# A change to a kernel

A Trainium2 kernel in Tile for eight cores. Each change is traced through the code before it is run; then its result is given, and at the end why.

## The inputs

From the reference program:

~~~python
kernel_name = 'mk_adaln_d1_jaxref_r4_8ba7d6'
~~~

The reference program's inputs, by name, type and shape, before any split over the cores:

~~~text
L0_attn_x: bfloat16 [1, 4096, 256]
L0_attn_Wq: bfloat16 [256, 256]
L0_attn_Wk: bfloat16 [256, 256]
L0_attn_Wv: bfloat16 [256, 256]
L0_attn_Wo: bfloat16 [256, 256]
L0_ffn_ln_scale: bfloat16 [256]
L0_ffn_ln_bias: bfloat16 [256]
L0_ffn_attn_w: bfloat16 [256, 256]
L0_ffn_attn_b: bfloat16 [256]
L0_ffn_gate_w: bfloat16 [8, 256]
L0_ffn_w1: bfloat16 [8, 256, 1024]
L0_ffn_b1: bfloat16 [8, 1024]
L0_ffn_w2: bfloat16 [8, 1024, 256]
L0_ffn_b2: bfloat16 [8, 256]
L0_ffn_next_w: bfloat16 [256, 256]
L0_ffn_next_b: bfloat16 [256]
L0_c: bfloat16 [1, 256]
L0_wmod: bfloat16 [256, 1536]
~~~

## The kernel

This version passes the check below. Parts that the changes do not touch are left out, as marked.

~~~python
import numpy as np
import ml_dtypes
import concourse.bass as bass
from concourse import mybir
FP32 = mybir.dt.float32
BF16 = mybir.dt.bfloat16
ALU = mybir.AluOpType
ACT = mybir.ActivationFunctionType
ENG = mybir.EngineType
AX = mybir.AxisListType
SHIFT = 48.0
DEN_MAX, DEN_MIN = 1e35, 1e-31
SCALE = 0.25
S, D, H, HD = 4096, 256, 16, 16
def input_shard_spec():
    return {}
def _consts():
    bf = ml_dtypes.bfloat16
    inv = 1.0 / 10000.0 ** (np.arange(0, HD, 2, dtype=np.float64) / HD)
    ang = np.arange(S, dtype=np.float64)[:, None] * inv[None, :]
    cos = np.repeat(np.cos(ang), 2, axis=1).T
    sin = np.repeat(np.sin(ang), 2, axis=1).T
    ktab = np.tile(np.concatenate([cos, sin], 0), (4, 1)).astype(np.float32)
    qtab = np.zeros((8, 128, 2, 512), np.float32)
    for i in range(8):
        qtab[i, :, 0] = np.tile(cos[:, i::8], (8, 1))
        qtab[i, :, 1] = np.tile(sin[:, i::8], (8, 1))
# ... lines 28 to 66 left out
    units, cur, room = [], [], 512
    for kt, lo, hi in segs:
# ... lines 69 to 79 left out
UNITS_A = _pack([(kt, 16 * kt, 512) for kt in range(32)])
UNITS_B = _pack(
    [(kt, 16 * kt, 384) for kt in range(24)] + [(kt, max(384, 16 * kt), 512) for kt in range(32)]
)
def kernel(tc, ins, outs):
# ... lines 85 to 88 left out
    ktab_d = nc.inline_tensor(ktab, name="ktab_c")
# ... lines 90 to 96 left out
    pid = nc.sync.partition_id()
# ... lines 98 to 105 left out
    ):
        early_cm = tc.sbuf_pool(name="early", bufs=1)
        ep = early_cm.__enter__()
        def psm(dt=FP32):
            return ps_m.tile([128, 512 if dt == FP32 else 1024], dt, name="m", tag="m")
        perm_t = cp.tile([128, 896], BF16, name="perm_t")
        ident = perm_t[:, 768:896]
        cT = cp.tile([128, 2], BF16, name="cT")
        wk_n = ep.tile([128, 2, 256], BF16, name="wk_n", tag="wkn")
        wq_n = ep.tile([128, 2, 256], BF16, name="wq_n", tag="wqn")
        wv_n = ep.tile([128, 2, 256], BF16, name="wv_n", tag="wvn")
        wmod = ep.tile([128, 2, 1536], BF16, name="wmod")
        x_own = cp.tile([128, 4, 256], BF16, name="x_own")
        xc = [None] * 8
        ct = [None] * 8
        qt_t = ep.tile([128, 2, 512], FP32, name="qt_t")
        mA_t = cp.tile([128, 128], BF16, name="mA_t")
        mI_t = cp.tile([128, 18], BF16, name="mI_t")
        ei_t = cp.tile([128, 2, 128], BF16, name="ei_t")
        idf = cp.tile([128, 128], FP32, name="idf")
        w1 = cp.tile([128, 8, 2, 1024], BF16, name="w1")
        b1p = cp.tile([128, 1024], BF16, name="b1p")
        b2p = cp.tile([128, 256], BF16, name="b2p")
        nbp = cp.tile([128, 256], BF16, name="nbp")
        one0 = cp.tile([128, 128], BF16, name="one0")
        lnsc = cp.tile([128, 2], BF16, name="lnsc")
        lnbi = cp.tile([128, 2], BF16, name="lnbi")
        attb = cp.tile([128, 2], BF16, name="attb")
        def ldw(t, name, eng):
            eng.dma_start(out=t[:], in_=ins[name].rearrange("(k p) d -> p k d", p=128))
        def ldx(c, eng=nc.sync):
            xc[c] = ep.tile([128, 4, 256], BF16, name=f"x{c}", tag="x", bufs=3)
            eng.dma_start(out=xc[c][:], in_=x[512 * c : 512 * c + 512, :].rearrange("(t p) d -> p t d", p=128))
        def ldct(c):
            ct[c] = ep.tile([128, 512], FP32, name=f"ct{c}", tag="ct", bufs=2)
            nc.sync.dma_start(out=ct[c][:], in_=ktab_d[:, 512 * c : 512 * c + 512])
        wm = ins["L0_wmod"].rearrange("(k p) d -> p k d", p=128)
        nc.sync.dma_start(
            out=x_own[:],
            in_=x.rearrange("(t p i) d -> i p t d", i=8, p=128)[bass.ds(pid, 1)].rearrange("i p t d -> p (i t) d"),
        )
        ldx(0, nc.scalar)
        ldw(wk_n, "L0_attn_Wk", nc.scalar)
        nc.sync.dma_start(out=perm_t[:], in_=perm_d[:, :])
        ldw(wq_n, "L0_attn_Wq", nc.scalar)
        nc.scalar.dma_start(out=cT[:], in_=ins["L0_c"][0, :].rearrange("(k p) -> p k", p=128))
        nc.scalar.dma_start(out=wmod[:, :, 0:512], in_=wm[:, :, 0:512])
        ldct(0)
        nc.sync.dma_start(out=qt_t[:], in_=qtab_d[bass.ds(pid, 1)].rearrange("i p a n -> p (i a) n"))
        ldw(wv_n, "L0_attn_Wv", nc.sync)
        nc.sync.dma_start(out=mA_t[:], in_=mA_d[bass.ds(pid, 1)].rearrange("i p n -> p (i n)"))
        nc.sync.dma_start(out=mI_t[:], in_=mI_d[:, :])
        ldx(1)
        ldct(1)
        ldx(2)
        def late_loads():
            nc.sync.dma_start(out=wmod[:, :, 512:1536], in_=wm[:, :, 512:1536])
            nc.sync.dma_start(out=idf[:], in_=idf_d[:, :])
            nc.sync.dma_start(out=ei_t[:], in_=ei_d[:, :, :])
            nc.sync.dma_start(out=b1p[0:8, :], in_=ins["L0_ffn_b1"][:, :])
            nc.sync.dma_start(out=b2p[0:8, :], in_=ins["L0_ffn_b2"][:, :])
            nc.sync.dma_start(out=nbp[0:1, :], in_=ins["L0_ffn_next_b"].rearrange("(o d) -> o d", o=1))
            for t, n in ((lnsc, "L0_ffn_ln_scale"), (lnbi, "L0_ffn_ln_bias"), (attb, "L0_ffn_attn_b")):
                nc.sync.dma_start(out=t[:], in_=ins[n].rearrange("(k p) -> p k", p=128))
        def load_w1():
            for e in range(8):
                nc.sync.dma_start(out=w1[:, e], in_=ins["L0_ffn_w1"][e].rearrange("(k p) h -> p k h", p=128))
        nhalf = cp.tile([128, 8], FP32, name="nhalf")
        nc.gpsimd.memset(nhalf[:], -0.5)
        onec = cp.tile([128, 1], BF16, name="onec")
        nc.gpsimd.memset(onec[:], 1.0)
        zer = cp.tile([128, 128], BF16, name="zer")
        nc.gpsimd.memset(zer[:], 0.0)
        c32 = cp.tile([128, 2], FP32, name="c32")
        ex = cp.tile([128, 2], FP32, name="ex")
        sc = cp.tile([128, 2], BF16, name="sc")
        nc.gpsimd.tensor_copy(out=c32[:], in_=cT[:])
        nc.scalar.activation(out=ex[:], in_=c32[:], func=ACT.Exp, scale=-1.0)
        par = cp.tile([128, 2], FP32, name="par")
        nc.gpsimd.tensor_copy(out=par[:], in_=mI_t[:, 16:18])
        modc = cp.tile([128, 4], FP32, name="modc")
        def silu():
            nc.vector.tensor_scalar(out=ex[:], in0=ex[:], scalar1=1.0, scalar2=None, op0=ALU.add)
            nc.vector.reciprocal(out=ex[:], in_=ex[:])
            nc.vector.tensor_mul(sc[:], c32[:], ex[:])
        def mod_cols():
            mps = psm()
            for m in range(4):
                for k in range(2):
                    nc.tensor.matmul(
                        mps[:, m : m + 1], lhsT=wmod[:, k, 128 * m : 128 * m + 128], rhs=sc[:, k : k + 1],
                        start=(k == 0), stop=(k == 1),
                    )
            nc.scalar.copy(out=modc[:, 0:2], in_=mps[:, 0:2])
            nc.scalar.activation(out=modc[:, 2:4], in_=mps[:, 2:4], func=ACT.Identity, bias=1.0)
        WK = ep.tile([128, 2, 512], BF16, name="WK")
        WQA = ep.tile([128, 2, 512], BF16, name="WQA")
        WQB = ep.tile([128, 2, 512], BF16, name="WQB")
        WV = ep.tile([128, 2, 256], BF16, name="WV")
        def wprep(dst, src, po, n, banks):
            for dk in range(2):
                for hf in range(2):
                    nc.tensor.matmul(
                        banks[dk][:, hf * n : hf * n + n], lhsT=src[:, hf, 128 * dk : 128 * dk + 128],
                        rhs=perm_t[:, po : po + n], start=True, stop=True,
                    )
            for dk in range(2):
                nc.scalar.copy(out=dst[:, dk, :], in_=banks[dk][:, 0 : 2 * n])
        def sbanks():
            sp = ps_s.tile([128, 2, 512], FP32, name="sp", tag="sp")
            return [sp[:, 0, :], sp[:, 1, :]]
        def rstd(mv, nt, name, pool):
            ve = pool.tile([128, nt], FP32, name="ve_" + name, tag=f"ve{nt}")
            rs = pool.tile([128, nt], FP32, name="rs_" + name, tag=f"rs{nt}")
            nc.vector.tensor_scalar(out=ve[:], in0=mv[:, :, 1], scalar1=1e-5, scalar2=None, op0=ALU.add)
            nc.gpsimd.tensor_tensor(out=rs[:], in0=ve[:], in1=nhalf[:, 0:nt], op=ALU.pow)
            return rs
        Z = {}
        def normed(src, name, key):
            st = wp.tile([128, 4, 6], FP32, name="st_" + name, tag="st4")
            mv = wp.tile([128, 4, 2], FP32, name="mv_" + name, tag="mv4")
            for t in range(2):
                nc.vector.bn_stats(out=st[:, t, :], in_=src[:, t, :])
            yield
            for t in range(2, 4):
                nc.vector.bn_stats(out=st[:, t, :], in_=src[:, t, :])
            for t in range(4):
                nc.vector.bn_aggr(out=mv[:, t, :], in_=st[:, t, :])
            rs = rstd(mv, 4, name, wp)
            yield
            z = ep.tile([128, 4, 256], BF16, name="z_" + name, tag="z4", bufs=3)
            Z[key] = z
            for t in range(4):
                nc.vector.tensor_scalar(
                    out=z[:, t, :], in0=src[:, t, :], scalar1=mv[:, t, 0:1], scalar2=rs[:, t : t + 1],
                    op0=ALU.subtract, op1=ALU.mult,
                )
                if t % 2:
                    yield
        def step(g):
            if g is not None:
                next(g, None)
        hT = [ep.tile([128, 2, 512], BF16, name=f"hT{c}", tag=f"hT{c}") for c in range(8)]
        hTo = ep.tile([128, 2, 512], BF16, name="hTo")
        def transp(z, dst, act=False):
            ps = psm(BF16)
            for dk in range(2):
                for t in range(4):
                    nc.tensor.transpose(
                        ps[:, dk * 512 + t * 128 : dk * 512 + t * 128 + 128], z[:, t, 128 * dk : 128 * dk + 128], ident
                    )
            for dk in range(2):
                if act:
                    nc.scalar.activation(
                        out=dst[:, dk, :], in_=ps[:, dk * 512 : dk * 512 + 512], func=ACT.Identity,
                        scale=modc[:, 2 + dk : 3 + dk], bias=modc[:, dk : dk + 1],
                    )
                else:
                    nc.vector.tensor_scalar(
                        out=dst[:, dk, :], in0=ps[:, dk * 512 : dk * 512 + 512],
                        scalar1=modc[:, 2 + dk : 3 + dk], scalar2=modc[:, dk : dk + 1], op0=ALU.mult, op1=ALU.add,
                    )
        KT = [[cp.tile([128, 512], BF16, name=f"KT{G}_{c}", tag=f"KT{G}_{c}") for c in range(8)] for G in range(4)]
        QT = [cp.tile([128, 2, 512], BF16, name=f"QT{G}", tag=f"QT{G}") for G in range(4)]
        VA = [cp.tile([128, 4, 16, 17], BF16, name=f"VA{c}", tag=f"VA{c}") for c in range(8)]
        def kproj(G, c):
            ps = psm()
            for dk in range(2):
                nc.tensor.matmul(
                    ps[:], lhsT=WK[:, dk, 128 * G : 128 * G + 128], rhs=hT[c][:, dk, :], start=(dk == 0), stop=(dk == 1)
                )
            nc.vector.tensor_tensor(out=KT[G][c][:], in0=ps[:], in1=ct[c][:], op=ALU.mult)
        def vproj(c, half):
            ps = psm()
            for tt in range(2):
                t = half * 2 + tt
                for dk in range(2):
                    nc.tensor.matmul(
                        ps[:, tt * 256 : tt * 256 + 256], lhsT=hT[c][:, dk, 128 * t : 128 * t + 128], rhs=WV[:, dk, :],
                        start=(dk == 0), stop=(dk == 1),
                    )
            nc.vector.tensor_copy(
                out=VA[c][:, 2 * half : 2 * half + 2, :, 0:16],
                in_=ps[:].rearrange("p (t h d) -> p t h d", t=2, h=16),
            )
        def qproj(G):
            pa, pb = psm(), psm()
            for w, ps in ((WQA, pa), (WQB, pb)):
                for dk in range(2):
                    nc.tensor.matmul(
                        ps[:], lhsT=w[:, dk, 128 * G : 128 * G + 128], rhs=hTo[:, dk, :], start=(dk == 0), stop=(dk == 1)
                    )
            ta = ep.tile([128, 512], FP32, name="ta", tag="ta")
            tb = ep.tile([128, 512], FP32, name="tb", tag="tb")
            nc.vector.tensor_tensor(out=ta[:], in0=pa[:], in1=qt_t[:, 0, :], op=ALU.mult)
            nc.vector.tensor_tensor(out=tb[:], in0=pb[:], in1=qt_t[:, 1, :], op=ALU.mult)
            tq = ep.tile([128, 512], BF16, name="tq", tag="tq")
            nc.vector.tensor_tensor(out=tq[:], in0=ta[:], in1=tb[:], op=ALU.add)
            for k in range(2):
                nc.vector.tensor_scalar(
                    out=QT[G][:, k, :], in0=tq[:], scalar1=par[:, k : k + 1], scalar2=None, op0=ALU.mult
                )
        nc.gpsimd.memset(VA[0][:, :, :, 16:17], 1.0)
        n0, no = normed(xc[0], "x0", 0), normed(x_own, "own", "own")
        wprep(WQA, wq_n, 256, 256, sbanks())
        ob0 = [ps_o.tile([128, 512], FP32, name=f"wt{k}", tag=f"ot{k}") for k in range(2)]
        wprep(WQB, wq_n, 512, 256, ob0)
        step(no)
        step(no)
        step(n0)
        silu()
        step(no)
        step(no)
        step(n0)
        mod_cols()
        transp(Z["own"], hTo, act=True)
        wprep(WK, wk_n, 0, 256, sbanks())
        step(n0)
        step(n0)
        transp(Z[0], hT[0])
        qproj(0)
        kproj(0, 0)
        wprep(WV, wv_n, 768, 128, sbanks())
        kproj(1, 0)
        qproj(1)
        n1 = normed(xc[1], "x1", 1)
        step(n1)
        step(n1)
        for t in (b1p, b2p, nbp, one0):
            nc.gpsimd.memset(t[:], 0.0)
        nc.gpsimd.memset(one0[0:1, :], 1.0)
        for c in range(1, 8):
            nc.gpsimd.memset(VA[c][:, :, :, 16:17], 1.0)
        late_loads()
        GA = cp.tile([128, 256], FP32, name="GA")
        SB = cp.tile([128, 256], FP32, name="SB")
        CB1 = cp.tile([128, 256], FP32, name="CB1")
        GB = cp.tile([128, 256], FP32, name="GB")
        WOP = cp.tile([128, 2, 256], BF16, name="WOP")
        WA = cp.tile([128, 2, 256], BF16, name="WA")
        WN = cp.tile([128, 2, 256], BF16, name="WN")
        def bg_mod():
            scb = ep.tile([128, 2, 128], BF16, name="scb")
            nc.vector.tensor_copy(out=scb[:], in_=sc[:].unsqueeze(2).to_broadcast([128, 2, 128]))
            tmp = ep.tile([128, 2, 256], FP32, name="gtmp")
            for i, (d0, d1) in enumerate(((GA, SB), (CB1, GB))):
                ps = psm()
                for k in range(2):
                    nc.tensor.matmul(
                        ps[:], lhsT=scb[:, k, :], rhs=wmod[:, k, 512 + 512 * i : 1024 + 512 * i],
                        start=(k == 0), stop=(k == 1),
                    )
                for j, d in enumerate((d0, d1)):
                    src = ps[:, 256 * j : 256 * j + 256]
                    if d is SB:
                        nc.vector.tensor_copy(out=d[:], in_=src)
                    elif d is CB1:
                        nc.vector.tensor_scalar(out=d[:], in0=src, scalar1=1.0, scalar2=None, op0=ALU.add)
                    else:
                        nc.vector.tensor_scalar(
                            out=tmp[:, 0, :], in0=src, scalar1=0.0, scalar2=2.0, op0=ALU.is_ge, op1=ALU.mult
                        )
                        nc.vector.tensor_scalar(
                            out=tmp[:, 1, :], in0=src, scalar1=-1.0, scalar2=None, op0=ALU.mult
                        )
                        nc.vector.tensor_tensor(out=tmp[:, 1, :], in0=tmp[:, 1, :], in1=src, op=ALU.max)
                        nc.vector.tensor_scalar(
                            out=tmp[:, 1, :], in0=tmp[:, 1, :], scalar1=0.25, scalar2=None, op0=ALU.max
                        )
                        nc.vector.scalar_tensor_tensor(
                            out=d[:], in0=tmp[:, 0, :], scalar=-1.0, in1=tmp[:, 1, :], op0=ALU.add, op1=ALU.mult
                        )
                yield
        def bg_wt(dst, src, gain):
            ps = psm(BF16)
            for k in range(2):
                for hf in range(2):
                    nc.tensor.transpose(
                        ps[:, k * 256 + hf * 128 : k * 256 + hf * 128 + 128], src[:, hf, 128 * k : 128 * k + 128], ident
                    )
            for k in range(2):
                if gain is None:
                    nc.vector.tensor_copy(out=dst[:, k, :], in_=ps[:, 256 * k : 256 * k + 256])
                else:
                    nc.vector.tensor_tensor(out=dst[:, k, :], in0=ps[:, 256 * k : 256 * k + 256], in1=gain[:], op=ALU.mult)
            yield
        attb32 = cp.tile([128, 2], FP32, name="attb32")
        lnsc32 = cp.tile([128, 2], FP32, name="lnsc32")
        avg = cp.tile([128, 128], BF16, name="avg")
        nc.gpsimd.tensor_copy(out=lnsc32[:], in_=lnsc[:])
        nc.gpsimd.tensor_copy(out=attb32[:], in_=attb[:])
        nc.gpsimd.memset(avg[:], 1.0 / 256)
        def bg_wa(src):
            ps = psm(BF16)
            for k in range(2):
                for hf in range(2):
                    nc.tensor.transpose(
                        ps[:, k * 256 + hf * 128 : k * 256 + hf * 128 + 128], src[:, hf, 128 * k : 128 * k + 128], ident
                    )
            wt = ep.tile([128, 2, 256], BF16, name="wa_t")
            nc.vector.tensor_copy(out=wt[:].rearrange("p k n -> p (k n)"), in_=ps[:, 0:512])
            ws = ep.tile([128, 2, 256], BF16, name="wa_s")
            for k in range(2):
                nc.vector.tensor_scalar(
                    out=ws[:, k, :], in0=wt[:, k, :], scalar1=lnsc32[:, k : k + 1], scalar2=None, op0=ALU.mult
                )
            yield
            pm = psm()
            for k in range(2):
                nc.tensor.matmul(pm[:, 0:256], lhsT=avg[:], rhs=ws[:, k, :], start=(k == 0), stop=(k == 1))
            for m in range(2):
                for k in range(2):
                    nc.tensor.matmul(
                        pm[:, 256 + m : 257 + m], lhsT=wt[:, k, 128 * m : 128 * m + 128], rhs=lnbi[:, k : k + 1],
                        start=(k == 0), stop=(k == 1),
                    )
            for k in range(2):
                nc.vector.tensor_tensor(out=WA[:, k, :], in0=ws[:, k, :], in1=pm[:, 0:256], op=ALU.subtract)
            nc.vector.tensor_tensor(out=attb32[:], in0=attb32[:], in1=pm[:, 256:258], op=ALU.add)
            yield
        def bg_chunk(c, nx):
            transp(Z[c], hT[c])
            step(nx)
            yield
            kproj(0, c)
            step(nx)
            yield
            vproj(c, 0)
            step(nx)
            yield
            vproj(c, 1)
            step(nx)
            yield
            kproj(1, c)
            yield
        def bg_all():
            vproj(0, 0)
            step(n1)
            yield
            vproj(0, 1)
            step(n1)
            yield
            for c in range(1, 8):
                if c + 2 < 8:
                    ldx(c + 2)
                if c + 1 < 8:
                    ldct(c + 1)
                nx = normed(xc[c + 1], f"x{c + 1}", c + 1) if c + 1 < 8 else None
                yield from bg_chunk(c, nx)
            ldct(0)
            load_w1()
            for G in (2, 3):
                qproj(G)
                yield
                kproj(G, 0)
                yield
        def bg_b():
            wo_n = ep.tile([128, 2, 256], BF16, name="wo_n", tag="wkn")
            wa_n = ep.tile([128, 2, 256], BF16, name="wa_n", tag="wqn")
            wn_n = ep.tile([128, 2, 256], BF16, name="wn_n", tag="wvn")
            ldw(wo_n, "L0_attn_Wo", nc.sync)
            ldw(wa_n, "L0_ffn_attn_w", nc.sync)
            ldw(wn_n, "L0_ffn_next_w", nc.sync)
            for c in range(1, 8):
                if c == 1:
                    ldct(1)
                if c < 7:
                    ldct(c + 1)
                for G in (2, 3):
                    kproj(G, c)
                    yield 1
                if c == 1:
                    for _ in bg_mod():
                        yield 1
                if c == 2:
                    for _ in bg_wt(WOP, wo_n, GA):
                        yield 1
                    for _ in bg_wa(wa_n):
                        yield 1
            for _ in bg_wt(WN, wn_n, None):
                yield 1
            early_cm.__exit__(None, None, None)
            late_cm = tc.sbuf_pool(name="late", bufs=1, reuse_waits="tile")
            lp = late_cm.__enter__()
            late.append(late_cm)
            late.append(lp)
            w2 = lp.tile([128, 8, 8, 256], BF16, name="w2")
            late.append(w2)
            for e in range(8):
                nc.sync.dma_start(out=w2[:, e], in_=ins["L0_ffn_w2"][e].rearrange("(k p) d -> p k d", p=128))
            ready.append(1)
        late = []
        ready = []
        OD = [cp.tile([128, 512], FP32, name=f"OD{G}", tag=f"OD{G}") for G in range(4)]
        bgq = []
        clock = [0]
        def add_bg(g):
            bgq.append([0, g])
        def bg():
            for ent in bgq:
                if ent[0] <= clock[0]:
                    try:
                        d = next(ent[1])
                        ent[0] = clock[0] + (d or 0)
                        return True
                    except StopIteration:
                        bgq.remove(ent)
                        return bg()
            return False
        def scores(unit, G, pr):
            sp = ps_s.tile([128, 2, 512], FP32, name="sp", tag="sp")
            off = 0
            offs = []
            for kt, lo, hi in unit:
                n = hi - lo
                c, kk = kt // 4, kt % 4
                diag = lo == 16 * kt
                for hh in range(2):
                    r = slice(64 * hh, 64 * hh + 64)
                    nc.tensor.matmul(
                        sp[:, hh, off : off + n], lhsT=KT[G][c][r, 128 * kk : 128 * kk + 128], rhs=QT[G][r, pr, lo:hi],
                        start=True, stop=not diag, skip_group_check=True,
                    )
                if diag:
                    for hh in range(2):
                        r = slice(64 * hh, 64 * hh + 64)
                        nc.tensor.matmul(
                            sp[:, hh, off : off + 16], lhsT=mA_t[r, :], rhs=mI_t[r, 0:16],
                            start=False, stop=True, skip_group_check=True,
                        )
                offs.append((kt, off, lo, hi))
                off += n
            pt = pp.tile([128, 2, 512], BF16, name="pt", tag="pt")
            nc.scalar.activation(out=pt[:, :, 0:off], in_=sp[:, :, 0:off], func=ACT.Exp, scale=SCALE, bias=-SHIFT)
            return (G, pr, offs, pt)
        def pv(ot, item):
            for n_i in range(len(item[0][2])):
                for G, pr, offs, pt in item:
                    kt, off, lo, hi = offs[n_i]
                    c, kk = kt // 4, kt % 4
                    for hh in range(2):
                        g = pr + 2 * hh
                        nc.tensor.matmul(
                            ot[G][32 * g : 32 * g + 17, lo:hi], lhsT=VA[c][:, kk, 4 * G + g, :],
                            rhs=pt[:, hh, off : off + hi - lo], start=False, stop=(kt == 31), skip_group_check=True,
                        )
        OT = {}
        pend = []
        def flush(hook):
            it = pend.pop(0)
            G = it[0][0]
            if G not in OT:
                OT[G] = ps_o.tile([128, 512], FP32, name=f"ot{G}", tag=f"ot{G % 2}")
                nc.tensor.matmul(
                    OT[G][:], lhsT=zer[:], rhs=KT[0][0][:], start=True, stop=False, skip_group_check=True
                )
            pv(OT, it)
            for kt, off, lo, hi in it[0][2]:
                if kt % 8 == 7 and lo // 128 == kt // 8:
                    t = kt // 8
                    nc.vector.tensor_copy(out=OD[G][:, 128 * t : 128 * t + 128], in_=OT[G][:, 128 * t : 128 * t + 128])
                    hook(G, t)
        def run_pass(units, groups, rate, hook, acc=0.0, slow=None):
            for unit in units:
                for G in groups:
                    clock[0] += 1
                    a = scores(unit, G, 0)
                    if len(pend) >= 2:
                        flush(hook)
                    acc += rate / 2
                    if acc >= 1:
                        acc -= 1
                        if slow is None or next(slow, 0) == 0:
                            bg()
                    elif slow is not None:
                        bg()
                    b = scores(unit, G, 1)
                    acc += rate / 2
                    if acc >= 1:
                        acc -= 1
                        if slow is None or next(slow, 0) == 0:
                            bg()
                    elif slow is not None:
                        bg()
                    pend.append([a, b])
        add_bg(bg_all())
        run_pass(UNITS_A, (0, 1), 1.25, lambda G, t: None, acc=-0.5)
        X2 = [cp.tile([128, 256], FP32, name=f"X2_{t}", tag=f"X2_{t}") for t in range(4)]
        XA = [cp.tile([128, 2, 128], BF16, name=f"XA_{t}", tag=f"XA_{t}") for t in range(4)]
        lim = cp.tile([128, 8], FP32, name="lim")
        def post(t, fast=False):
# ... lines 597 to 600 left out
            rec = wp.tile([128, 16], FP32, name="rec")
# ... lines 602 to 605 left out
            on = wp.tile([128, 16, 16], BF16, name="on")
# ... lines 607 to 613 left out
        def post_rest(t, on, fast):
# ... lines 615 to 618 left out
            onT = wp.tile([128, 256], BF16, name="onT")
# ... lines 620 to 627 left out
            st = wp.tile([128, 6], FP32, name="st1", tag="st1")
            mv = wp.tile([128, 1, 2], FP32, name="mv1", tag="mv1")
# ... lines 630 to 632 left out
            y = wp.tile([128, 256], FP32, name="y")
# ... lines 634 to 637 left out
            flb = wp.tile([128, 256], BF16, name="flb")
# ... lines 639 to 644 left out
            st2 = wp.tile([128, 6], FP32, name="st2", tag="st1")
            mv2 = wp.tile([128, 1, 2], FP32, name="mv2", tag="mv1")
# ... lines 647 to 649 left out
            flT = wp.tile([128, 256], BF16, name="flT")
# ... lines 651 to 660 left out
            xa = wp.tile([128, 256], BF16, name="xa")
# ... lines 662 to 681 left out
        HP = [None] * 4
# ... lines 683 to 697 left out
        def pre_ffn(t):
            yield from post(t)
            while not ready:
                yield 1
            HP[t] = late[1].tile([128, 2, 512], FP32, name=f"HP{t}", tag=f"HP{t}")
            for mh in range(2):
                ps = psm()
                ffn1_mm(t, mh, ps)
                nc.vector.tensor_copy(out=HP[t][:, mh, :], in_=ps[:])
                yield 1
        def hook(G, t):
            if G == 3:
                g = pre_ffn(t) if t < 2 else post(t, fast=(t == 3))
                if t < 3:
                    add_bg(g)
                posts.append(g)
        slow = bg_b()
        run_pass(UNITS_B, (2, 3), 0.85, hook, slow=slow)
        for _ in slow:
            pass
        while pend:
            flush(hook)
        late_cm, lp, w2 = late
        obA = lp.tile([128, 528], BF16, name="obA")
        ob = [obA[:, 256 * t : 256 * t + 256] for t in range(2)]
        ob += [lp.tile([128, 256], BF16, name=f"ob{t}", tag=f"ob{t}")[:] for t in (2, 3)]
        evA = lp.tile([128, 8, 528], BF16, name="evA")
        slot = [0]
        def pst(dt=FP32):
            slot[0] += 1
            n = 512 if dt == FP32 else 1024
            if slot[0] % 2:
                return psm(dt)
            k = (slot[0] // 2) % 2
            return ps_o.tile([128, n], dt, name="ox", tag=f"ot{k}")
        def ffn(t, lp=lp, w2=w2, ob=ob, act=False):
            hg = lp.tile([128, 8, 128], BF16, name="hg", tag="hg", bufs=3)
# ... lines 735 to 738 left out
            else:
                src = ps_s.tile([128, 2, 512], FP32, name="sp", tag="sp")
# ... lines 741 to 754 left out
            eo = wp.tile([128, 256], BF16, name="eo")
# ... lines 756 to 761 left out
            eoT = wp.tile([128, 256], BF16, name="eoT")
# ... lines 763 to 770 left out
            ge = wp.tile([128, 256], FP32, name="ge")
# ... lines 772 to 774 left out
            yield
        def gather(*moves):
            with tc.collective(
                replica_groups=[list(range(8))], shared_outs=[m[0] for m in moves], sems=len(moves)
            ) as cc:
# ... lines 780 to 783 left out
                for sem, inc, (dst, _, _) in zip(cc.sems, incs, moves):
                    cc.wait_inc(sem, inc, acquire=[dst])
            for _, _, rows in moves:
                for t, e in rows:
# ... lines 788 to 790 left out
        def drain(n):
            while bgq and n:
                clock[0] += 4
                bg()
                n -= 1
        def unsafe_columns():
            u = wp.tile([128, 8], FP32, name="unsafe")
            nc.gpsimd.tensor_scalar(out=u[:, 0:4], in0=lim[:, 0:4], scalar1=DEN_MAX, scalar2=None, op0=ALU.is_gt)
            nc.gpsimd.tensor_scalar(out=u[:, 4:8], in0=lim[:, 4:8], scalar1=DEN_MIN, scalar2=None, op0=ALU.is_lt)
            nc.gpsimd.tensor_copy(out=obA[:, 512:520], in_=u[:])
            nc.gpsimd.tensor_copy(out=obA[:, 520:528], in_=u[:])
        def unsafe_sum():
            ub = wp.tile([128, 1], BF16, name="ub")
            ui = wp.tile([1, 1], mybir.dt.int32, name="ui")
            nc.vector.tensor_reduce(out=ub[:], in_=evA[:, :, 512:528], axis=AX.XY, op=ALU.max)
            pu = psm()
            nc.tensor.matmul(pu[0:1, 0:1], lhsT=ub[:], rhs=onec[:], start=True, stop=True)
            nc.vector.tensor_scalar(out=ui[:], in0=pu[0:1, 0:1], scalar1=1.0, scalar2=None, op0=ALU.min)
            return ui
# ... lines 810 to 830 left out
        ev2 = lp.tile([128, 8, 256], BF16, name="ev2", tag="ev2")
        ev3 = lp.tile([128, 8, 256], BF16, name="ev3", tag="ev3")
# ... lines 833 to 845 left out
        with tc.If(unsafe > 0), tc.sbuf_pool(name="exact", bufs=1) as xp:
            w2x = xp.tile([128, 8, 8, 256], BF16, name="w2x")
            for e in range(8):
                nc.sync.dma_start(out=w2x[:, e], in_=ins["L0_ffn_w2"][e].rearrange("(k p) d -> p k d", p=128))
            mB_t = xp.tile([128, 2, 512], BF16, name="mB_t")
# ... lines 851 to 853 left out
            def exact_heads(t):
                onx = xp.tile([128, 16, 16], BF16, name="onx", tag="onx", bufs=2)
                for h in range(16):
                    G, g = divmod(h, 4)
                    r = slice(64 * (g // 2), 64 * (g // 2) + 64)
                    lq = QT[G][r, g % 2, 128 * t : 128 * t + 128]
                    mx = xp.tile([128, 4], FP32, name="mx", tag="mx", bufs=2)
                    nm = xp.tile([128, 1], FP32, name="nm", tag="nm", bufs=2)
                    def masked(j):
                        sp = ps_s.tile([128, 2, 512], FP32, name="sp", tag="sp")
                        for k in range(2):
                            nc.tensor.matmul(
                                sp[:, k, :], lhsT=lq, rhs=KT[G][2 * j + k][r, :], start=True, stop=True,
                                skip_group_check=True,
                            )
                        if j < t:
                            return sp
                        sm = xp.tile([128, 2, 512], FP32, name="sm", tag="sm", bufs=2)
                        nc.vector.tensor_tensor(out=sm[:], in0=sp[:], in1=mB_t[:], op=ALU.add)
                        return sm
                    for j in range(t + 1):
                        nc.vector.tensor_reduce(out=mx[:, j : j + 1], in_=masked(j)[:], axis=AX.XY, op=ALU.max)
                    nc.vector.tensor_reduce(out=nm[:], in_=mx[:, 0 : t + 1], axis=AX.X, op=ALU.max)
                    nc.vector.tensor_scalar(out=nm[:], in0=nm[:], scalar1=-SCALE, scalar2=None, op0=ALU.mult)
                    po = ps_o.tile([128, 512], FP32, name="pox", tag=f"ot{h % 2}")
                    for j in range(t + 1):
                        pe = pp.tile([128, 2, 512], BF16, name="pt", tag="pt")
# ... lines 881 to 887 left out
                        pT = pp.tile([128, 2, 512], BF16, name="pt", tag="pt")
                        nc.vector.tensor_copy(out=pT[:].rearrange("p a n -> p (a n)"), in_=pst_[:])
                        for m in range(8):
                            nc.tensor.matmul(
                                po[:, 0:17], lhsT=pT[:, m // 4, 128 * (m % 4) : 128 * (m % 4) + 128],
                                rhs=VA[2 * j + m // 4][:, m % 4, h, :], start=(j == 0 and m == 0),
                                stop=(j == t and m == 7),
                            )
                    rx = xp.tile([128, 1], FP32, name="rx", tag="rx", bufs=2)
                    nc.vector.reciprocal(out=rx[:], in_=po[:, 16:17])
                    nc.vector.tensor_scalar(
                        out=onx[:, h, :], in0=po[:, 0:16], scalar1=rx[:, 0:1], scalar2=None, op0=ALU.mult
                    )
                return onx
            for t in range(4):
                HP[t] = None
                for _ in post_rest(t, exact_heads(t), False):
                    pass
                obx = xp.tile([128, 256], BF16, name="obx", tag="obx", bufs=2)
                evx = xp.tile([128, 8, 256], BF16, name="evx", tag="evx", bufs=2)
# ... lines 908 to 911 left out
~~~

## The check

Each version is built for the chip and then run in the instruction-level simulator with its race detector on. The run must end, and the outputs must be finite and agree with the reference within bounds. A version can fail by a data race, a semaphore race, a deadlock, NaN or inf, wrong values, a read of memory that it has not written, or a refusal by the build. The simulator fills memory that was never written with NaN and refuses most reads of bytes that still belong to an earlier tile. Tile gives a tile its slot at its first write; tiles of one tag take their slots in the order in which the code first writes them, while other ready work may be reordered; a deadlock over slots is found when the kernel is built. The race detector takes semaphore waits and drains, with what follows from them, as order. Queue order serves between TensorE's matmuls and transposes, except in the row-tile case below; on another engine it does not order a compute instruction's write after an earlier compute instruction's read, whatever the distance. It also counts as data races, when nothing orders them, two engines on one PSUM bank and 32-partition quadrant, reads included; two matmuls from different row tiles of one tiling mode into one bank and quadrant; and two Pool instructions in which different Q7 cores both read or both write the same 16 partitions, the cores being counted from each operand's start partition. A wait on an engine's compute instruction covers its earlier compute instructions. Most reads of SBUF or PSUM bytes last written under another tensor's name are refused, padding included.

## Change 1, to the kernel above

~~~diff
--- before.py
+++ after.py
@@ -116,8 +116,8 @@
         wv_n = ep.tile([128, 2, 256], BF16, name="wv_n", tag="wvn")
         wmod = ep.tile([128, 2, 1536], BF16, name="wmod")
         x_own = cp.tile([128, 4, 256], BF16, name="x_own")
-        xc = [None] * 8
-        ct = [None] * 8
+        xc = {}
+        ct = {}
         qt_t = ep.tile([128, 2, 512], FP32, name="qt_t")
         mA_t = cp.tile([128, 128], BF16, name="mA_t")
         mI_t = cp.tile([128, 18], BF16, name="mI_t")
@@ -134,11 +134,13 @@
         def ldw(t, name, eng):
             eng.dma_start(out=t[:], in_=ins[name].rearrange("(k p) d -> p k d", p=128))
         def ldx(c, eng=nc.sync):
-            xc[c] = ep.tile([128, 4, 256], BF16, name=f"x{c}", tag="x", bufs=3)
-            eng.dma_start(out=xc[c][:], in_=x[512 * c : 512 * c + 512, :].rearrange("(t p) d -> p t d", p=128))
+            xc[c] = ep.tile([128, 4, 256], BF16, name=f"x{c}")
+            rows = x[512 * c : 512 * c + 512, :] if c != "k" else x.rearrange("(c r) d -> c r d", c=8)[bass.ds(pid, 1)].rearrange("c r d -> (c r) d")
+            eng.dma_start(out=xc[c][:], in_=rows.rearrange("(t p) d -> p t d", p=128))
         def ldct(c):
-            ct[c] = ep.tile([128, 512], FP32, name=f"ct{c}", tag="ct", bufs=2)
-            nc.sync.dma_start(out=ct[c][:], in_=ktab_d[:, 512 * c : 512 * c + 512])
+            ct[c] = ep.tile([128, 512], FP32, name=f"ct{c}")
+            cols = ktab_d[:, 512 * c : 512 * c + 512] if c != "k" else ktab_d[:, bass.ds(pid * 512, 512)]
+            nc.sync.dma_start(out=ct[c][:], in_=cols)
         wm = ins["L0_wmod"].rearrange("(k p) d -> p k d", p=128)
         nc.sync.dma_start(
             out=x_own[:],
@@ -155,9 +157,10 @@
         ldw(wv_n, "L0_attn_Wv", nc.sync)
         nc.sync.dma_start(out=mA_t[:], in_=mA_d[bass.ds(pid, 1)].rearrange("i p n -> p (i n)"))
         nc.sync.dma_start(out=mI_t[:], in_=mI_d[:, :])
+        ldx("k")
+        ldct("k")
         ldx(1)
         ldct(1)
-        ldx(2)
         def late_loads():
             nc.sync.dma_start(out=wmod[:, :, 512:1536], in_=wm[:, :, 512:1536])
             nc.sync.dma_start(out=idf[:], in_=idf_d[:, :])
@@ -245,7 +248,7 @@
         def step(g):
             if g is not None:
                 next(g, None)
-        hT = [ep.tile([128, 2, 512], BF16, name=f"hT{c}", tag=f"hT{c}") for c in range(8)]
+        hT = {c: ep.tile([128, 2, 512], BF16, name=f"hT{c}") for c in (0, 1, "k")}
         hTo = ep.tile([128, 2, 512], BF16, name="hTo")
         def transp(z, dst, act=False):
             ps = psm(BF16)
@@ -265,16 +268,24 @@
                         out=dst[:, dk, :], in0=ps[:, dk * 512 : dk * 512 + 512],
                         scalar1=modc[:, 2 + dk : 3 + dk], scalar2=modc[:, dk : dk + 1], op0=ALU.mult, op1=ALU.add,
                     )
-        KT = [[cp.tile([128, 512], BF16, name=f"KT{G}_{c}", tag=f"KT{G}_{c}") for c in range(8)] for G in range(4)]
+        KG = [cp.tile([128, 8, 512], BF16, name=f"KG{G}") for G in range(4)]
+        VG = cp.tile([128, 8, 4, 16, 17], BF16, name="VG")
+        KL = {(G, c): ep.tile([128, 512], BF16, name=f"KL{G}_{c}") for G in range(2) for c in range(2)}
+        KS = [ep.tile([128, 512], BF16, name=f"KS{G}") for G in range(4)]
+        VL = {c: ep.tile([128, 4, 16, 17], BF16, name=f"VL{c}") for c in (0, 1, "k")}
         QT = [cp.tile([128, 2, 512], BF16, name=f"QT{G}", tag=f"QT{G}") for G in range(4)]
-        VA = [cp.tile([128, 4, 16, 17], BF16, name=f"VA{c}", tag=f"VA{c}") for c in range(8)]
+        def keys(G, c):
+            return KL[G, c][:] if (G, c) in KL else KG[G][:, c, :]
+        def values(G, c):
+            return VL[c][:] if (G, c) in KL else VG[:, c]
         def kproj(G, c):
             ps = psm()
             for dk in range(2):
                 nc.tensor.matmul(
                     ps[:], lhsT=WK[:, dk, 128 * G : 128 * G + 128], rhs=hT[c][:, dk, :], start=(dk == 0), stop=(dk == 1)
                 )
-            nc.vector.tensor_tensor(out=KT[G][c][:], in0=ps[:], in1=ct[c][:], op=ALU.mult)
+            dst = KS[G] if c == "k" else KL[G, c]
+            nc.vector.tensor_tensor(out=dst[:], in0=ps[:], in1=ct[c][:], op=ALU.mult)
         def vproj(c, half):
             ps = psm()
             for tt in range(2):
@@ -285,7 +296,7 @@
                         start=(dk == 0), stop=(dk == 1),
                     )
             nc.vector.tensor_copy(
-                out=VA[c][:, 2 * half : 2 * half + 2, :, 0:16],
+                out=VL[c][:, 2 * half : 2 * half + 2, :, 0:16],
                 in_=ps[:].rearrange("p (t h d) -> p t h d", t=2, h=16),
             )
         def qproj(G):
@@ -305,7 +316,8 @@
                 nc.vector.tensor_scalar(
                     out=QT[G][:, k, :], in0=tq[:], scalar1=par[:, k : k + 1], scalar2=None, op0=ALU.mult
                 )
-        nc.gpsimd.memset(VA[0][:, :, :, 16:17], 1.0)
+        for c in (0, "k", 1):
+            nc.gpsimd.memset(VL[c][:, :, :, 16:17], 1.0)
         n0, no = normed(xc[0], "x0", 0), normed(x_own, "own", "own")
         wprep(WQA, wq_n, 256, 256, sbanks())
         ob0 = [ps_o.tile([128, 512], FP32, name=f"wt{k}", tag=f"ot{k}") for k in range(2)]
@@ -328,14 +340,12 @@
         wprep(WV, wv_n, 768, 128, sbanks())
         kproj(1, 0)
         qproj(1)
-        n1 = normed(xc[1], "x1", 1)
-        step(n1)
-        step(n1)
+        nk, n1 = normed(xc["k"], "xk", "k"), normed(xc[1], "x1", 1)
+        step(nk)
+        step(nk)
         for t in (b1p, b2p, nbp, one0):
             nc.gpsimd.memset(t[:], 0.0)
         nc.gpsimd.memset(one0[0:1, :], 1.0)
-        for c in range(1, 8):
-            nc.gpsimd.memset(VA[c][:, :, :, 16:17], 1.0)
         late_loads()
         GA = cp.tile([128, 256], FP32, name="GA")
         SB = cp.tile([128, 256], FP32, name="SB")
@@ -347,7 +357,7 @@
         def bg_mod():
             scb = ep.tile([128, 2, 128], BF16, name="scb")
             nc.vector.tensor_copy(out=scb[:], in_=sc[:].unsqueeze(2).to_broadcast([128, 2, 128]))
-            tmp = ep.tile([128, 2, 256], FP32, name="gtmp")
+            tmp = ep.tile([128, 2, 256], FP32, name="gtmp", tag="tb")
             for i, (d0, d1) in enumerate(((GA, SB), (CB1, GB))):
                 ps = psm()
                 for k in range(2):
@@ -402,9 +412,9 @@
                     nc.tensor.transpose(
                         ps[:, k * 256 + hf * 128 : k * 256 + hf * 128 + 128], src[:, hf, 128 * k : 128 * k + 128], ident
                     )
-            wt = ep.tile([128, 2, 256], BF16, name="wa_t")
+            wt = ep.tile([128, 2, 256], BF16, name="wa_t", tag="tq")
             nc.vector.tensor_copy(out=wt[:].rearrange("p k n -> p (k n)"), in_=ps[:, 0:512])
-            ws = ep.tile([128, 2, 256], BF16, name="wa_s")
+            ws = ep.tile([128, 2, 256], BF16, name="wa_s", tag="ta")
             for k in range(2):
                 nc.vector.tensor_scalar(
                     out=ws[:, k, :], in0=wt[:, k, :], scalar1=lnsc32[:, k : k + 1], scalar2=None, op0=ALU.mult
@@ -423,67 +433,77 @@
                 nc.vector.tensor_tensor(out=WA[:, k, :], in0=ws[:, k, :], in1=pm[:, 0:256], op=ALU.subtract)
             nc.vector.tensor_tensor(out=attb32[:], in0=attb32[:], in1=pm[:, 256:258], op=ALU.add)
             yield
-        def bg_chunk(c, nx):
-            transp(Z[c], hT[c])
-            step(nx)
-            yield
-            kproj(0, c)
-            step(nx)
-            yield
-            vproj(c, 0)
-            step(nx)
-            yield
-            vproj(c, 1)
-            step(nx)
-            yield
-            kproj(1, c)
-            yield
+        def share(*moves):
+            with tc.collective(
+                replica_groups=[list(range(8))], shared_outs=[m[0] for m in moves], sems=len(moves)
+            ) as cc:
+                incs = [
+                    cc.remote_dma_broadcast_einops(dst, src, remote_sem=sem, repeat="R p f -> S p R f")
+                    for sem, (dst, src) in zip(cc.sems, moves)
+                ]
+                for sem, inc, (dst, _) in zip(cc.sems, incs, moves):
+                    cc.wait_inc(sem, inc, acquire=[dst])
+        shared = []
         def bg_all():
             vproj(0, 0)
+            step(nk)
+            yield
+            vproj(0, 1)
+            step(nk)
+            yield
+            transp(Z["k"], hT["k"])
             step(n1)
             yield
-            vproj(0, 1)
+            kproj(0, "k")
             step(n1)
             yield
-            for c in range(1, 8):
-                if c + 2 < 8:
-                    ldx(c + 2)
-                if c + 1 < 8:
-                    ldct(c + 1)
-                nx = normed(xc[c + 1], f"x{c + 1}", c + 1) if c + 1 < 8 else None
-                yield from bg_chunk(c, nx)
-            ldct(0)
+            kproj(1, "k")
+            step(n1)
+            yield
+            vproj("k", 0)
+            step(n1)
+            yield
+            vproj("k", 1)
+            share(
+                (KG[0][:], KS[0][:]),
+                (VG[:].rearrange("p c t h d -> p c (t h d)"), VL["k"][:].rearrange("p t h d -> p (t h d)")),
+                (KG[1][:], KS[1][:]),
+            )
+            shared.append("share")
+            yield
+            transp(Z[1], hT[1])
+            yield
+            kproj(0, 1)
+            shared.append("K0")
+            yield
+            kproj(1, 1)
+            shared.append("K1")
+            yield
+            vproj(1, 0)
+            yield
+            vproj(1, 1)
+            shared.append("V")
+            yield
+            kproj(2, "k")
+            yield
+            kproj(3, "k")
+            share((KG[2][:], KS[2][:]), (KG[3][:], KS[3][:]))
             load_w1()
-            for G in (2, 3):
-                qproj(G)
-                yield
-                kproj(G, 0)
-                yield
-        def bg_b():
             wo_n = ep.tile([128, 2, 256], BF16, name="wo_n", tag="wkn")
             wa_n = ep.tile([128, 2, 256], BF16, name="wa_n", tag="wqn")
             wn_n = ep.tile([128, 2, 256], BF16, name="wn_n", tag="wvn")
             ldw(wo_n, "L0_attn_Wo", nc.sync)
             ldw(wa_n, "L0_ffn_attn_w", nc.sync)
             ldw(wn_n, "L0_ffn_next_w", nc.sync)
-            for c in range(1, 8):
-                if c == 1:
-                    ldct(1)
-                if c < 7:
-                    ldct(c + 1)
-                for G in (2, 3):
-                    kproj(G, c)
-                    yield 1
-                if c == 1:
-                    for _ in bg_mod():
-                        yield 1
-                if c == 2:
-                    for _ in bg_wt(WOP, wo_n, GA):
-                        yield 1
-                    for _ in bg_wa(wa_n):
-                        yield 1
-            for _ in bg_wt(WN, wn_n, None):
-                yield 1
+            yield
+            for G in (2, 3):
+                qproj(G)
+                yield
+            yield from bg_mod()
+            yield from bg_wt(WOP, wo_n, GA)
+            yield from bg_wa(wa_n)
+            yield from bg_wt(WN, wn_n, None)
+        def to_late():
             early_cm.__exit__(None, None, None)
             late_cm = tc.sbuf_pool(name="late", bufs=1, reuse_waits="tile")
             lp = late_cm.__enter__()
@@ -512,6 +532,9 @@
                         bgq.remove(ent)
                         return bg()
             return False
+        def need(what):
+            while what not in shared:
+                assert bg()
         def scores(unit, G, pr):
             sp = ps_s.tile([128, 2, 512], FP32, name="sp", tag="sp")
             off = 0
@@ -523,7 +546,7 @@
                 for hh in range(2):
                     r = slice(64 * hh, 64 * hh + 64)
                     nc.tensor.matmul(
-                        sp[:, hh, off : off + n], lhsT=KT[G][c][r, 128 * kk : 128 * kk + 128], rhs=QT[G][r, pr, lo:hi],
+                        sp[:, hh, off : off + n], lhsT=keys(G, c)[r, 128 * kk : 128 * kk + 128], rhs=QT[G][r, pr, lo:hi],
                         start=True, stop=not diag, skip_group_check=True,
                     )
                 if diag:
@@ -546,7 +569,7 @@
                     for hh in range(2):
                         g = pr + 2 * hh
                         nc.tensor.matmul(
-                            ot[G][32 * g : 32 * g + 17, lo:hi], lhsT=VA[c][:, kk, 4 * G + g, :],
+                            ot[G][32 * g : 32 * g + 17, lo:hi], lhsT=values(G, c)[:, kk, 4 * G + g, :],
                             rhs=pt[:, hh, off : off + hi - lo], start=False, stop=(kt == 31), skip_group_check=True,
                         )
         OT = {}
@@ -554,10 +577,12 @@
         def flush(hook):
             it = pend.pop(0)
             G = it[0][0]
+            if 4 <= it[0][2][-1][0] < 8:
+                need("V")
             if G not in OT:
                 OT[G] = ps_o.tile([128, 512], FP32, name=f"ot{G}", tag=f"ot{G % 2}")
                 nc.tensor.matmul(
-                    OT[G][:], lhsT=zer[:], rhs=KT[0][0][:], start=True, stop=False, skip_group_check=True
+                    OT[G][:], lhsT=zer[:], rhs=QT[0][:, 0, :], start=True, stop=False, skip_group_check=True
                 )
             pv(OT, it)
             for kt, off, lo, hi in it[0][2]:
@@ -565,31 +590,29 @@
                     t = kt // 8
                     nc.vector.tensor_copy(out=OD[G][:, 128 * t : 128 * t + 128], in_=OT[G][:, 128 * t : 128 * t + 128])
                     hook(G, t)
-        def run_pass(units, groups, rate, hook, acc=0.0, slow=None):
+        def run_pass(units, groups, rate, hook, acc=0.0):
             for unit in units:
                 for G in groups:
                     clock[0] += 1
+                    if unit[-1][0] >= 8:
+                        need("share")
+                    elif unit[-1][0] >= 4 and G < 2:
+                        need(f"K{G}")
                     a = scores(unit, G, 0)
                     if len(pend) >= 2:
                         flush(hook)
                     acc += rate / 2
                     if acc >= 1:
                         acc -= 1
-                        if slow is None or next(slow, 0) == 0:
-                            bg()
-                    elif slow is not None:
                         bg()
                     b = scores(unit, G, 1)
                     acc += rate / 2
                     if acc >= 1:
                         acc -= 1
-                        if slow is None or next(slow, 0) == 0:
-                            bg()
-                    elif slow is not None:
                         bg()
                     pend.append([a, b])
         add_bg(bg_all())
-        run_pass(UNITS_A, (0, 1), 1.25, lambda G, t: None, acc=-0.5)
+        run_pass(UNITS_A, (0, 1), 1.5, lambda G, t: None)
         X2 = [cp.tile([128, 256], FP32, name=f"X2_{t}", tag=f"X2_{t}") for t in range(4)]
         XA = [cp.tile([128, 2, 128], BF16, name=f"XA_{t}", tag=f"XA_{t}") for t in range(4)]
         lim = cp.tile([128, 8], FP32, name="lim")
@@ -711,10 +734,12 @@
                 if t < 3:
                     add_bg(g)
                 posts.append(g)
-        slow = bg_b()
-        run_pass(UNITS_B, (2, 3), 0.85, hook, slow=slow)
-        for _ in slow:
-            pass
+        while bgq:
+            bg()
+        while pend:
+            flush(lambda G, t: None)
+        to_late()
+        run_pass(UNITS_B, (2, 3), 2.0, hook)
         while pend:
             flush(hook)
         late_cm, lp, w2 = late
@@ -863,7 +888,7 @@
                         sp = ps_s.tile([128, 2, 512], FP32, name="sp", tag="sp")
                         for k in range(2):
                             nc.tensor.matmul(
-                                sp[:, k, :], lhsT=lq, rhs=KT[G][2 * j + k][r, :], start=True, stop=True,
+                                sp[:, k, :], lhsT=lq, rhs=KG[G][r, 2 * j + k, :], start=True, stop=True,
                                 skip_group_check=True,
                             )
                         if j < t:
@@ -890,7 +915,7 @@
                         for m in range(8):
                             nc.tensor.matmul(
                                 po[:, 0:17], lhsT=pT[:, m // 4, 128 * (m % 4) : 128 * (m % 4) + 128],
-                                rhs=VA[2 * j + m // 4][:, m % 4, h, :], start=(j == 0 and m == 0),
+                                rhs=VG[:, 2 * j + m // 4, m % 4, h, :], start=(j == 0 and m == 0),
                                 stop=(j == t and m == 7),
                             )
                     rx = xp.tile([128, 1], FP32, name="rx", tag="rx", bufs=2)
~~~

### Trace

**Step 1, the hunks in order.**
- `xc`, `ct` become dicts. `ldx` and `ldct` lose tags `x` and `ct` and gain key `"k"`, with pid-indexed reads of `x` and `ktab_d`.
- Startup loads: `ldx(2)` goes; `ldx("k")` and `ldct("k")` come.
- `hT` keeps three tiles: 0, 1, `"k"`.
- `KT` and `VA` become `KG[4]` [128,8,512] and `VG` [128,8,4,16,17] in `cp`, with `KL`, `KS`, `VL` in `ep`; `keys` and `values` choose between them.
- `kproj`, `vproj` and the ones memsets get new destinations.
- `nk` is added before `n1`.
- `gtmp`, `wa_t`, `wa_s` move to tags `tb`, `tq`, `ta`.
- `share` is new (two collectives); `bg_all` is rewritten; `bg_b` is folded into it; its tail becomes `to_late`.
- `need` is new; `flush` and `run_pass` call it; the seed matmul reads `QT[0]`.
- Between passes: background drained, `pend` flushed, `to_late()`, pass B at rate 2.0.
- The exact path reads `KG` and `VG`.

**Step 2, the pid-indexed loads.** For pid 7, `x.rearrange("(c r) d -> c r d", c=8)[bass.ds(pid, 1)]` gives rows 3584..4095, then `(t p) d -> p t d` gives [128,4,256], the tile's shape. `ktab_d[:, bass.ds(pid * 512, 512)]` ends at column 7·512+512 = 4096 = S. Both are issued on `nc.sync`, where `pid` was read. Rows and rotary columns cover the same 512 keys, so chunk pid of K and V agrees with its table.

**Step 3, do the untagged tiles collide?** Each has its own name: `x0`, `xk`, `x1`, `KL0_0`, `KS3` and so on. If an untagged tile takes its given name as tag, each has its own slot. The passing code has no untagged tile in a loop that settles it, so this rests on the builder. The names themselves are all distinct.

**Step 4, space.** `KG` is 4·8192 = 32768 bytes, exactly the old 32·1024. `VG` is 8·2176 = 17408, the old `VA` sum. In `ep`: `ct` +2048, `hT` −10240, `KL` +4096, `KS` +4096, `VL` +6528, three retagged tiles −4096, so +2432. The early pool is about 67 KB. The late pool that replaces it holds `w2` 32768, `HP` 16384, `evA` 8448, `ev2`/`ev3` 16384 and more. On these figures the early pool is not the peak.

**Step 5, retagged slots.** `tb` and `gtmp` are both 2048 bytes; `tq` and `wa_t` 1024; `wa_s` 1024 in `ta`'s 2048. With one slot, can `gtmp` block on a live `tb`? `qproj(3)` is written before `yield from bg_mod()`, and its last reader of `tb` is the add into `tq`. `tq`'s readers are the two `par` multiplies. No later `qproj` exists. Each new tile is fully written before it is read. `wo_n` takes `wk_n`'s slot, whose last reader is `wprep(WK…)` in the setup.

**Step 6, normalisation generators.** `normed` needs four `next` calls to finish `Z`. `nk` gets two in setup and two in `bg_all`, then `transp(Z["k"], …)`. `n1` gets four, after `transp`, both `kproj("k")` and `vproj("k", 0)`; `transp(Z[1], …)` is later. Tag `z4` with three slots is first written by own, 0, k, 1. The fourth waits only on `transp(Z["own"], …)`, long traced.

**Step 7, does pass A read before a write?** Initially `KL[0,0]` and `KL[1,0]` exist. Rate 1.5 adds 0.75 per half: bg runs at halves 2, 3 and 4, giving `vproj(0,0)`, `vproj(0,1)`, `transp`. The first flush comes in the third iteration, at half 5, after both halves of `VL[0]`. Tiles kt 4..7 have 448+432+416+400 = 1696 columns, more than three units, so some unit ends in 4..7 for each G; the first one touching kt 4 calls `need(f"K{G}")`. Its flush calls `need("V")`. A unit that ends at kt 8 or more calls `need("share")`, which is appended after the collective that fills `KG[0]`, `VG`, `KG[1]`. A unit mixing kt 7 and 8 finds K and V of chunk 1 already traced. Every `assert bg()` is met while the generator has yields left, since `None` gives a delay of 0.

**Step 8, the collective.** `KS[0]`, `KS[1]` and both halves of `VL["k"]` are written before `share`; the ones column comes from `nc.gpsimd.memset(VL[c][:, :, :, 16:17], 1.0)`. Source [128,512] and destination [128,8,512] match `R p f -> S p R f`; for V, 4·16·17 = 1088 on both sides. `cc.wait_inc(sem, inc, acquire=[dst])` stands before any read, one semaphore per move. All cores trace the same order, so none waits on a collective that a peer issues after one waiting on it. The remote call in `gather` is left out, so its form cannot be compared. Remote writes must keep clear of crossbar transposes, the Trainium skill says in its account of hangs; the printed transposes are TensorE ones.

**Step 9, can late tiles overwrite `KS` while a send reads it?** Early bytes go to `w2` after `early_cm.__exit__`. The pool is opened with `reuse_waits="tile"`, so reuse waits on each tile's accessors, the sends being traced accessors of `KS` and `VL["k"]`. The exact loop has `obx` at two slots over four trips, which suggests the same tracking of sends, though its gather lines are omitted.

**Step 10, pass change.** `while bgq: bg()` ends because all delays are 0. `while pend: flush(...)` emits the last reads of `KL` and `VL` before `to_late()`. `ready` is set before any `pre_ffn`. `OT[2]` and `OT[3]` reuse `ot0` and `ot1` after the `OD` copies of pass A. For G of 2 or 3, `(G, c) in KL` is false, so `KG` and `VG` are read; `KG[2]` and `KG[3]` are filled by the second `share`, traced before pass B.

**Step 11, remaining operands.** The seed uses zeros against `QT[0][:, 0, :]`, finite after `qproj(0)`, so it gives zeros. Banks and row tiles of the score matmuls do not change: hh 0 and 1 still write `sp[:, 0]` and `sp[:, 1]`, 2 KiB each. Exact reads `KG[G][r, 2*j+k, :]` and `VG[:, 2*j+m//4, m%4, h, :]`, which keep the old indices.

**Step 12, weighing.** No printed line leads to a fault. The riskiest new access is the read of `KG` and `VG` that peers fill; `cc.wait_inc(sem, inc, acquire=[dst])`, with `need("share")` ahead of the readers, closes it. What remains is the builder's default tag and its tracking of send sources. The forecast is a pass.

Verdict before the run: it passes the check (chance of passing: 77 in 100).

### Result

The version passed the check.

## Why change 1 passed

A near version read memory that it had not written, or went out of bounds:

~~~text
concourse.bass_interp.WorkerFailure: Worker process crashed during simulation: 1 (exit code 1), 7 (exit code 1)
Worker 1 raised RuntimeError: Attempt to read data for sbuf tensor KL1_1_191 (id: 56) accessed memory that's uninitialized
(The other workers' errors are in this exception's `raised`, and on stderr.)
~~~

From that version to this one:

~~~diff
--- before.py
+++ after.py
@@ -470,15 +470,18 @@
                 (KG[1][:], KS[1][:]),
             )
-            shared.append(1)
+            shared.append("share")
             yield
             transp(Z[1], hT[1])
             yield
             kproj(0, 1)
+            shared.append("K0")
+            yield
+            kproj(1, 1)
+            shared.append("K1")
             yield
             vproj(1, 0)
             yield
             vproj(1, 1)
-            yield
-            kproj(1, 1)
+            shared.append("V")
             yield
             kproj(2, "k")
@@ -530,4 +533,7 @@
                         return bg()
             return False
+        def need(what):
+            while what not in shared:
+                assert bg()
         def scores(unit, G, pr):
             sp = ps_s.tile([128, 2, 512], FP32, name="sp", tag="sp")
@@ -572,4 +578,6 @@
             it = pend.pop(0)
             G = it[0][0]
+            if 4 <= it[0][2][-1][0] < 8:
+                need("V")
             if G not in OT:
                 OT[G] = ps_o.tile([128, 512], FP32, name=f"ot{G}", tag=f"ot{G % 2}")
@@ -585,8 +593,10 @@
         def run_pass(units, groups, rate, hook, acc=0.0):
             for unit in units:
-                while unit[-1][0] >= 8 and not shared:
-                    bg()
                 for G in groups:
                     clock[0] += 1
+                    if unit[-1][0] >= 8:
+                        need("share")
+                    elif unit[-1][0] >= 4 and G < 2:
+                        need(f"K{G}")
                     a = scores(unit, G, 0)
                     if len(pend) >= 2:
~~~

The easiest place to break is chunk 1 in pass A. `keys(1, 1)` reads `KL[1, 1]`, which is written only when the trace reaches `kproj(1, 1)` in the background generator. Tile orders a read after writes already traced, so a read traced first has no writer to wait for. That rule comes from the message together with the code.

The near version stopped with "sbuf tensor KL1_1_191 … uninitialized". There `kproj(1, 1)` was the twelfth background piece, and the only gate was `while unit[-1][0] >= 8 and not shared`, which does not cover units ending in tiles 4..7. At 0.75 per half the twelfth piece runs at the end of half 16. Tiles 0..3 hold 512+496+480+464 = 1952 columns. If units fill 512 columns (most of `_pack` is left out), the fourth unit already touches tile 4, and group 1 scores it at halves 15 and 16, before that piece. The message names `KL1_1`, which only `kproj(1, 1)` writes and only group 1's chunk 1 scores read, so one of those reads was traced ahead of the write; that it was this unit's read rests on `_pack`.

Now `kproj(1, 1)` is the tenth piece, due at half 14. More firmly, `elif unit[-1][0] >= 4 and G < 2: need(f"K{G}")` runs the generator until the label appended after the write exists, whatever the rate. `need("share")` does the same ahead of tiles that peers fill, and `acquire=[dst]` makes those later reads wait for the count.

On a chip. No chip run of this version is shown, and a pass in the simulator leaves that open.

The trace in hindsight. The forecast was right. Step 7 decided it, tracing `need(f"K{G}")` ahead of the chunk 1 scores.

Step 4 has two false numbers. "`HP` 16384": `pre_ffn` runs only for `t < 2`, so the printed lines allocate 2·4096 = 8192. "`ev2`/`ev3` 16384": each is 8·256·2 = 4096, so 8192 together. Its conclusion falls with them: the printed late tiles then come to 65824, below the early pool's 67 KB.

Step 10 has a false sentence: `while pend: flush(...)` does not emit the last reads of `KL` and `VL`. `KL` is read only in `scores`, and what `pend` still holds after pass A is the last unit, whose `pv` reads come from `VG`. The last reads of `KL` and `VL` are traced much earlier, so they still stand before `to_late()`.

Steps 3 and 9 rested on guesses about default tags and the tracking of send sources. The passing run settles the default tags for these tiles and shows no checker fault in the reuse. Step 7 also leaned on `_pack`, left out.

To carry over. When producers move into background pieces interleaved with consumers, check for every tile that the write is traced before the first read; an explicit gate ahead of the reader, or draining the background queue, ensures it whatever the pacing rate, and a gate on later tiles alone leaves the earlier ones to the pacing rate.
